# A change to a kernel

A Trainium2 kernel in raw Bass. Each change is traced through the code before it is run; then its result is given, and at the end why.

## The inputs

The reference program's inputs, by name, type and shape:

~~~text
x: float32 [6250, 256]
src: int32 [206250]
dst: int32 [206250]
edge_weight1: float32 [206250, 1]
L0_gnn_W1: float32 [256, 256]
L0_gnn_b1: float32 [256]
L0_gnn_W2: float32 [256, 256]
L0_gnn_b2: float32 [256]
L0_ffn_router_w: float32 [8, 256]
L0_ffn_w1: float32 [8, 256, 256]
L0_ffn_b1: float32 [8, 256]
L0_ffn_w2: float32 [8, 256, 256]
L0_ffn_b2: float32 [8, 256]
~~~

## The kernel

This version passes the check below. Parts that the changes do not touch are left out, as marked.

~~~python
import concourse.bass as bass
from concourse import mybir
from contextlib import ExitStack
F32 = mybir.dt.float32
F16 = mybir.dt.float16
I32 = mybir.dt.int32
ALU = mybir.AluOpType
ACT = mybir.ActivationFunctionType
AX = mybir.AxisListType.X
P = 128
D = 256
HALF = D // P
N_NODES = 6250
N_EDGES = 206250
EXPERTS = 8
TILES = -(-N_NODES // P)
# ... lines 17 to 20 left out
GROUPS_PER_STEP = 3
STEPS = TILES
CHUNKS_PER_STEP = GROUP * GROUPS_PER_STEP
CHUNKS = STEPS * CHUNKS_PER_STEP
GROUPS = STEPS * GROUPS_PER_STEP
CHUNKS_PAD = CHUNKS + GROUP
# ... lines 27 to 31 left out
BATCH = 7
# ... lines 33 to 37 left out
PARTS = GROUPS // PART
# ... lines 39 to 47 left out
def gnn_ffn_kernel(nc, x, src, dst, weight, gnn_w1, gnn_b1, gnn_w2, gnn_b2,
                   router, moe_w1, moe_b1, moe_w2, moe_b2, out):
    ctx = ExitStack()
    with ctx:
# ... lines 52 to 54 left out
        def sem(name):
            if name not in semaphores:
                semaphores[name] = ctx.enter_context(nc.semaphore(name))
            return semaphores[name]
        table_1 = nc.dram_tensor("table_1", [NODES, D], F32, kind="Internal").ap()
# ... lines 60 to 66 left out
        w_edge = sb("w_edge", [P, CHUNKS_PAD])
        idx = sb("idx", [P, 2, GROUPS_PER_STEP, GROUP], I32)
        base_f = sb("base_f", [P, GROUPS + 1])
        base_i = sb("base_i", [P, GROUPS + 1], I32)
# ... lines 71 to 77 left out
        router_sb = sb("router_sb", [P, HALF, EXPERTS])
        moe_w1_sb = sb("moe_w1_sb", [P, EXPERTS, HALF, D])
        moe_w2_sb = sb("moe_w2_sb", [P, EXPERTS, HALF, D])
        moe_b1_sb = sb("moe_b1_sb", [P, EXPERTS * HALF])
        moe_b2_sb = sb("moe_b2_sb", [EXPERTS, D])
# ... lines 83 to 90 left out
        setup_ctx = ExitStack()
        def tmp(name, shape, dt=F32, within=setup_ctx):
            return within.enter_context(nc.sbuf_tensor(name, shape, dt))
        dst_i = tmp("dst_i", [P, CHUNKS_PAD], I32)
        extent = tmp("extent", [P, 2, GROUPS + 1])
        extent_all = tmp("extent_all", [P, 2, GROUPS + 1])
        span = tmp("span", [P, GROUPS + 1])
        span_max = tmp("span_max", [P, 1])
        span_i = tmp("span_i", [P, 1], I32)
        slack = tmp("slack", [P, GROUPS + 1])
        slack_min = tmp("slack_min", [P, 1])
        tile_due = tmp("tile_due", [P, GROUPS + 3])
        zeros = tmp("zeros", [P, P], F16)
        iota_lo = tmp("iota_lo", [P, LO], F16)
        iota_hi = tmp("iota_hi", [P, HI], F16)
        deg_root = tmp("deg_root", [P, TILES])
        stats = tmp("stats", [P, TILES, 6])
        mean = tmp("mean", [P, TILES])
        var = tmp("var", [P, TILES])
# ... lines 110 to 115 stand in the diff
        s_extent = sem("extent_ready")
        s_extent_all = sem("extent_reduced")
        s_var = sem("variance_ready")
        s_std = sem("deviation_ready")
# ... lines 120 to 126 stand in the diff
                chain[0] += 1
                ins.then_inc(s_chain_v, 1)
            dve.wait_ge(s_chain_v, chain[0])
        with nc.Block() as block:
            @block.sync
            def _(sp):
                sp.dma_start(dst_i[:], dst).then_inc(s_edge, 16)
# ... lines 134 to 140 stand in the diff
            def _(act):
                act.dma_start(w1_sb[:], gnn_w1.rearrange("(k p) n -> p k n", p=P)).then_inc(s_wt, 16)
                act.dma_start(b1_sb[:], gnn_b1.partition_broadcast(P)).then_inc(s_wt, 16)
                act.dma_start(w2_sb[:], gnn_w2.rearrange("(k p) n -> p k n", p=P)).then_inc(s_wt, 16)
                act.dma_start(b2_sb[:], gnn_b2.partition_broadcast(P)).then_inc(s_wt, 16)
                act.dma_start(router_sb[:], router.rearrange("(k p) n -> p k n", p=P)).then_inc(s_moe, 16)
                act.dma_start(moe_b1_sb[:], moe_b1).then_inc(s_moe, 16)
                act.dma_start(moe_b2_sb[:], moe_b2).then_inc(s_moe, 16)
            @block.gpsimd
            def _(pool):
                def iota_of(out, pattern, base=0, per_partition=0):
                    nc.gpsimd.iota(out, pattern=pattern, base=base, channel_multiplier=per_partition,
                                   allow_small_or_imprecise_dtypes=True).then_inc(s_const, 1)
                iota_of(tile_due[:], [[P, STEPS + 1], [0, GROUPS_PER_STEP]], base=-P)
                nc.gpsimd.memset(eps[:], EPS).then_inc(s_const, 1)
                iota_of(iota[:], [[1, P]])
                iota_of(iota_lo[:], [[1, LO]])
                iota_of(iota_hi[:], [[1, HI]])
                nc.gpsimd.memset(zeros[:], 0.0).then_inc(s_const, 1)
# ... lines 160 to 168 left out
            def _(dve):
# ... lines 170 to 176 left out
                dve_steps(dve,
                          nc.vector.tensor_tensor(span[:], extent_all[:, 0, :], extent_all[:, 1, :], ALU.add),
                          nc.vector.tensor_scalar(base_f[:], extent_all[:, 0, :], -1.0, None, ALU.mult))
                dve_steps(dve,
                          nc.vector.tensor_reduce(span_max[:], span[:, 0:GROUPS], AX, ALU.max),
                          nc.vector.tensor_copy(base_i[:], base_f[:]),
                          nc.vector.tensor_tensor(slack[:], base_f[:], tile_due[:, 1:GROUPS + 2], ALU.subtract))
                dve_steps(dve,
                          nc.vector.tensor_copy(span_i[:], span_max[:]),
                          nc.vector.tensor_reduce(slack_min[:], slack[:, 0:GROUPS], AX, ALU.min))
# ... lines 187 to 191 left out
                dve_steps(dve,
                          nc.vector.tensor_scalar(choice_i[:, 0:1], span_i[:], 1.0, None, ALU.add),
                          nc.vector.tensor_tensor(choice_i[:, 1:2], slack_min[:], span_max[:], ALU.mult))
        def norm_factors_dve(dve):
            dve.wait_ge(s_x, PASSES * 16)
            with dve.Fori(0, PASSES) as it:
# ... lines 198 to 203 left out
            nc.vector.tensor_tensor(mean[:], mean_even, mean_odd, ALU.add).then_inc(s_factor, 1)
            nc.vector.tensor_tensor(gap[:], mean_even, mean_odd, ALU.subtract).then_inc(s_factor, 1)
            nc.vector.tensor_tensor(var[:], squares_even, squares_odd, ALU.add).then_inc(s_factor, 1)
# ... lines 207 to 211 left out
            nc.vector.scalar_tensor_tensor(var[:], gap[:], 0.25, var[:], ALU.mult, ALU.add).then_inc(s_var, 1)
# ... lines 213 to 233 left out
        def degrees_of_windows(temporary):
# ... lines 235 to 240 left out
            base_hi_i = tmp_("base_high_i", [P, GROUPS + 1], I32)
            base_hi = tmp_("base_high", [P, GROUPS + 1], F32)
            low_hot = tmp_("low_hot", [P, PARTS_PER_PASS, PART * GROUP, LOW], F16)
            high_hot = tmp_("high_hot", [P, PARTS_PER_PASS, PART * GROUP, HIGHS], F16)
            blocks = tmp_("count_blocks", [LOWS, GROUPS, BLOCK], F16)
# ... lines 246 to 250 left out
            sets = [(0, P), (P, GROUPS)]
# ... lines 252 to 263 left out
            with nc.Block() as block:
# ... lines 265 to 272 left out
                def _(dve):
# ... lines 274 to 282 left out
                    nc.vector.tensor_tensor(hi_h[:].rearrange("p (g c) -> p g c", c=GROUP),
                                            digit_i[:].rearrange("p (g c) -> p g c", c=GROUP),
                                            bc(base_hi[:].unsqueeze(2), [P, GROUPS + 1, GROUP]),
# ... lines 286 to 290 left out
                    with dve.Fori(0, PARTS // PARTS_PER_PASS) as it:
# ... lines 292 to 300 left out
                    nc.vector.tensor_tensor(dst_rel[:].rearrange("p (g c) -> p g c", c=GROUP),
                                            dst_f[:].rearrange("p (g c) -> p g c", c=GROUP),
                                            bc(base_f[:].unsqueeze(2), [P, GROUPS + 1, GROUP]), ALU.subtract)
# ... lines 304 to 317 left out
                def _(act):
                    with act.Fori(0, PARTS // PARTS_PER_PASS) as it:
# ... lines 320 to 337 left out
                def _(pe):
# ... lines 339 to 344 left out
                    with pe.Fori(0, PARTS // PARTS_PER_PASS) as it:
# ... lines 346 to 379 left out
        def degrees_of_edges(temporary):
# ... lines 381 to 385 left out
            onehot_lo = tmp_("onehot_lo", [P, GROUPS_PER_STEP, GROUP, LO], F16)
            onehot_hi = tmp_("onehot_hi", [P, GROUPS_PER_STEP, GROUP, HI], F16)
# ... lines 388 to 395 left out
            with nc.Block() as block:
# ... lines 397 to 412 left out
                def _(dve):
# ... lines 414 to 422 left out
                    with dve.Fori(0, STEPS) as it:
                        for j in range(GROUPS_PER_STEP):
                            dve.wait_ge(s_used, it * GROUPS_PER_STEP + j + 1)
# ... lines 426 to 437 left out
                def _(pe):
                    pe.sem_inc(s_used, GROUPS_PER_STEP)
                    nc.tensor.matmul(bank[3][0:LO, 0:HI], zeros[:, 0:LO], zeros[:, 0:HI], start=True, stop=False)
                    with pe.Fori(0, STEPS) as it:
                        for j in range(GROUPS_PER_STEP):
                            pe.wait_ge(s_hot, (it * GROUPS_PER_STEP + j) * 2 + 2)
# ... lines 444 to 459 left out
        place = sb("place", [P, GROUPS_PER_STEP, GROUP, WINDOW])
# ... lines 461 to 463 left out
        comb_t = sb("comb_t", [EXPERTS, P])
        def write_first_table():
# ... lines 466 to 472 left out
            with nc.Block() as block:
                @block.sync
                def _(sp):
                    with sp.Fori(0, PASSES) as it:
                        tiles = bass.ds(it * BATCH, BATCH)
                        sp.wait_ge(s_g, it * BATCH + (BATCH + 2))
                        sp.dma_start(table_1_tiles[:, tiles, :], rows[:, tiles, :]).then_inc(s_store, 16)
# ... lines 480 to 484 left out
                def _(act):
# ... lines 486 to 488 left out
                    with act.Fori(0, PASSES) as it:
# ... lines 490 to 497 left out
                def _(pe):
# ... lines 499 to 509 left out
                    with pe.Fori(0, PASSES) as it:
# ... lines 511 to 522 left out
                def _(dve):
                    with dve.Fori(0, PASSES) as it:
                        for j in range(BATCH):
                            t = it * BATCH + j
                            dve.wait_ge(s_h, t + 1)
                            nc.vector.scalar_tensor_tensor(row(t), b1_sb[:], dinv[:, bass.ds(t, 1)],
                                                           bank[3 + j % 2][:, 0:D], ALU.mult, ALU.add)\
                                .then_inc(s_g, 1)
        def windows(tag):
            s_window = sem(f"windows_{tag}")
            def make(dve):
                nc.vector.tensor_copy(base_i[:], base_f[:]).then_inc(s_window, 1)
                nc.vector.tensor_tensor(dst_rel[:].rearrange("p (g c) -> p g c", c=GROUP),
                                        dst_f[:].rearrange("p (g c) -> p g c", c=GROUP),
                                        bc(base_f[:].unsqueeze(2), [P, GROUPS + 1, GROUP]),
# ... lines 538 to 540 left out
        def edge_sums(tag, table, layer):
            s_idx = [sem(f"indices_{tag}{j}") for j in range(GROUPS_PER_STEP)]
            s_row = [sem(f"rows_gathered_{tag}{j}") for j in range(GROUPS_PER_STEP)]
            s_last = [sem(f"last_rows_gathered_{tag}{j}") for j in range(GROUPS_PER_STEP)]
# ... lines 545 to 551 left out
            def sp_indices(sp, it, j, n):
                sp.wait_ge(s_sum, n + 1)
                sp.dma_start(idx[:, layer, j, :], src[:, bass.ds(it * CHUNKS_PER_STEP + j * GROUP, GROUP)])\
                    .then_inc(s_idx[j], 16)
# ... lines 556 to 564 left out
            def dve_place(dve, it, j, n):
                c = it * CHUNKS_PER_STEP + j * GROUP
                slot = place[:, j % GROUPS_PER_STEP]
# ... lines 568 to 572 left out
                nc.vector.tensor_tensor(slot, slot, bc(w_edge[:, bass.ds(c, GROUP)].unsqueeze(2),
                                                       [P, GROUP, WINDOW]), ALU.mult).then_inc(s_place, 1)
            def dve_add(dve, it, j, n):
                first = dve.value_load(base_i[0:1, bass.ds(it * GROUPS_PER_STEP + j, 1)], min_val=0, max_val=NODES)
# ... lines 577 to 579 left out
                nc.vector.tensor_tensor(window, window, bank[1][:, 0:HALF * WINDOW]
                                        .rearrange("p (k n) -> p k n", k=HALF), ALU.add).then_inc(s_add, 1)
            def act_copy(act, n):
                act.wait_ge(s_sum, n + 1 + GROUPS_PER_STEP)
                nc.scalar.activation(sum_rows[:], bank[0][0:WINDOW, 0:D], ACT.Copy).then_inc(s_copy, 1)
# ... lines 585 to 601 left out
            def wait_added(eng, n):
                eng.wait_ge(s_add, n + 2)
            parts = Parts()
            parts.sp_indices = sp_indices
            parts.sp_first_indices = sp_first_indices
            parts.pool_gather = pool_gather
            parts.dve_place = dve_place
            parts.dve_add = dve_add
            parts.act_copy = act_copy
            parts.pe_sum = pe_sum
            parts.pe_transpose = pe_transpose
            parts.wait_added = wait_added
            parts.s_add = s_add
            parts.s_row = s_row
            parts.s_last = s_last
            parts.s_sum = s_sum
            parts.s_turn = s_turn
            return parts
        def sum_edges_in_rounds(tag, table, layer, rounds):
            make_windows = windows(tag)
            e = edge_sums(tag, table, layer)
            s_next = sem(f"next_round_{tag}")
            with nc.Block() as block:
# ... lines 625 to 630 stand in the diff
                    pe.sem_inc(e.s_sum, GROUPS_PER_STEP)
            with nc.Fori(0, rounds) as rnd:
                with nc.Block() as block:
                    def steps(eng):
                        with eng.Fori(0, STEPS) as it:
                            for j in range(GROUPS_PER_STEP):
                                step = rnd * STEPS + it
                                yield it, j, step, step * GROUPS_PER_STEP + j
                    @block.sync
                    def _(sp):
                        for it, j, step, n in steps(sp):
                            e.sp_indices(sp, it, j, n)
                    @block.gpsimd
                    def _(pool):
                        for it, j, step, n in steps(pool):
                            e.pool_gather(pool, j, step)
                    @block.vector
                    def _(dve):
                        for it, j, step, n in steps(dve):
                            e.dve_place(dve, it, j, n)
                            e.dve_add(dve, it, j, n)
                        nc.vector.tensor_scalar(base_i[:], base_i[:], float(WINDOW), float(NODES), ALU.add,
                                                ALU.min).then_inc(s_next, 1)
                        nc.vector.tensor_scalar(dst_rel[:], dst_rel[:], -float(WINDOW), None, ALU.add)\
# ... lines 655 to 658 left out
                    def _(act):
                        for it, j, step, n in steps(act):
                            e.act_copy(act, n)
                    @block.tensor
                    def _(pe):
                        for it, j, step, n in steps(pe):
                            e.pe_sum(pe, it, j, n)
                            e.pe_transpose(pe, n)
                with nc.Block() as block:
                    @block.gpsimd
                    def _(pool):
                        pool.dma_reset()
                        for j in range(GROUPS_PER_STEP):
                            pool.sem_clear(e.s_row[j])
                            pool.sem_clear(e.s_last[j])
        def second_table():
            relu_t, biased, table_row, own_row, summed = [buf_a[:, i, :] for i in range(5)]
# ... lines 676 to 696 left out
            def dve_own(dve, m):
                dve.wait_ge(s_own_t, m + 1)
                nc.vector.tensor_tensor(summed.rearrange("p (k n) -> p k n", k=HALF),
                                        bank[4][:, 0:D].rearrange("p (k n) -> p k n", k=HALF),
                                        agg[:, :, bass.ds(m * P, P)], ALU.add).then_inc(s_summed, 1)
            def act_relu(act, m):
                act.wait_ge(s_summed, m + 1)
                nc.scalar.activation(relu_t, summed, ACT.Relu).then_inc(s_relu, 1)
# ... lines 705 to 710 left out
            def dve_bias(dve, m):
                dve.wait_ge(s_u, m + 1)
                nc.vector.scalar_tensor_tensor(biased, bank[2][:, 0:D], dinv[:, bass.ds(m, 1)], b2_sb[:],
                                               ALU.mult, ALU.add).then_inc(s_v, 1)
# ... lines 715 to 739 left out
            parts.act_relu = act_relu
# ... lines 741 to 748 left out
        def expert_tiles():
# ... lines 750 to 752 left out
            logits_p, comb_t_p, bias_p = bank[3][:, 0:EXPERTS], bank[3][0:EXPERTS, P:2 * P], bank[3][:, D:2 * D]
# ... lines 754 to 784 left out
            def chain_restart(dve):
                dve.sem_clear(s_chain)
                chain[0] = 0
# ... lines 788 to 791 left out
            def credits(pe):
                pe.wait_ge(s_moe, 16 * EXPERT_WEIGHTS)
# ... lines 794 to 796 left out
            def sp_load(sp, m, first=False):
                if not first:
                    sp.wait_ge(s_x1, m)
                sp.dma_start(x_in, x[bass.ds(m * P, P), :]).then_inc(s_x, 16)
            def act_relu(act, m, first=False):
                if not first:
                    act.wait_ge(s_rows, m)
                nc.scalar.activation(relu_t.rearrange("p (k n) -> p k n", k=HALF),
                                     agg[:, :, bass.ds(m * P, P)], ACT.Relu).then_inc(s_relu, 1)
            def pe_rows(pe, m):
                pe.wait_ge(s_relu, m + 1)
                for k in range(HALF):
                    last = nc.tensor.transpose(rows_p[:, k * P:(k + 1) * P], relu_t[:, k * P:(k + 1) * P], ident[:])
                last.then_inc(s_rows, 1)
            def dve_residual(dve, m):
                dve.wait_ge(s_rows, m + 1)
                dve.wait_ge(s_x, m * 16 + 16)
                nc.vector.scalar_tensor_tensor(x1, rows_p, dinv[:, bass.ds(m, 1)], x_in, ALU.mult,
                                               ALU.add).then_inc(s_x1, 1)
                dve.wait_ge(s_x1, m + 1)
                step(dve, nc.vector.bn_stats(mstat, x1))
                nc.vector.bn_aggr(mv, mstat).then_inc(s_var, 1)
            def act_std(act, m):
                act.wait_ge(s_var, m + 1)
                nc.scalar.activation(inv_std, mv[:, 1:2], ACT.Sqrt, bias=eps[:, 0:1]).then_inc(s_std, 1)
            def dve_normalise(dve, m, first=False):
                dve.wait_ge(s_std, m + 1)
                step(dve, nc.vector.reciprocal(inv_std, inv_std))
                step(dve, nc.vector.scalar_tensor_tensor(neg_mean, mv[:, 0:1], -1.0, inv_std, ALU.mult, ALU.mult))
                if not first:
                    dve.wait_ge(s_yt, m)
                nc.vector.tensor_scalar(y, x1, inv_std, neg_mean, ALU.mult, ALU.add).then_inc(s_y, 1)
                dve.wait_ge(s_y, m + 1)
                step(dve, nc.vector.tensor_tensor(x1_y, x1, y, ALU.add))
            def pe_y(pe, m, first=False):
                pe.wait_ge(s_y, m + 1)
                if not first:
                    pe.wait_ge(s_yt_sb, m)
                for k in range(HALF):
                    last = nc.tensor.transpose(y_t_p[:, k * P:(k + 1) * P], y[:, k * P:(k + 1) * P], ident[:])
                last.then_inc(s_yt, 1)
            def act_y_t(act, t):
                act.wait_ge(s_yt, t + 1)
                act.wait_ge(s_hid, t * EXPERTS + 1)
                nc.scalar.activation(y_t, y_t_p, ACT.Copy).then_inc(s_yt_sb, 1)
            def pe_logits(pe, t):
                pe.wait_ge(s_yt_sb, t + 1)
                for k in range(HALF):
                    last = nc.tensor.matmul(logits_p, y_t[:, k * P:(k + 1) * P], router_sb[:, k, :],
                                            start=(k == 0), stop=(k == 1))
                last.then_inc(s_logit, 1)
            def dve_logit_max(dve, t):
                dve.wait_ge(s_logit, t + 1)
                nc.vector.tensor_reduce(neg_max, logits_p, AX, ALU.max, negate=True).then_inc(s_nmax, 1)
            def act_exp(act, t):
                act.wait_ge(s_nmax, t + 1)
                nc.scalar.activation(prob, logits_p, ACT.Exp, bias=neg_max, accum_out=exp_sum).then_inc(s_exp, 1)
            def dve_combine(dve, t):
                dve.wait_ge(s_exp, t + 1)
                step(dve, nc.vector.reciprocal(exp_inv, exp_sum))
                step(dve, nc.vector.tensor_scalar(prob, prob, exp_inv, None, ALU.mult))
                step(dve, nc.vector.max(top_p, prob))
                step(dve, nc.vector.max_index(top_u[:], top_p, prob))
                step(dve, nc.vector.tensor_copy(top_i, top_u[:]))
                step(dve, nc.vector.tensor_tensor(pair_sum, top_p[:, 0:1], top_p[:, 1:2], ALU.add))
                step(dve, nc.vector.tensor_scalar(pair_sum, pair_sum, 1e-12, None, ALU.max))
                step(dve, nc.vector.reciprocal(pair_inv, pair_sum))
                step(dve, nc.vector.tensor_scalar(top_w, top_p[:, 0:2], pair_inv, None, ALU.mult))
                step(dve, nc.vector.tensor_scalar(comb_0, iota[:, 0:EXPERTS], top_i[:, 0:1], top_w[:, 0:1],
                                                  ALU.is_equal, ALU.mult))
                step(dve, nc.vector.tensor_scalar(comb_1, iota[:, 0:EXPERTS], top_i[:, 1:2], top_w[:, 1:2],
                                                  ALU.is_equal, ALU.mult))
                nc.vector.tensor_tensor(comb, comb_0, comb_1, ALU.add).then_inc(s_comb, 1)
            def pe_combine_t(pe, t):
                pe.wait_ge(s_comb, t + 1)
                nc.tensor.transpose(comb_t_p, comb, ident[:]).then_inc(s_comb_t, 1)
            def act_combine_t(act, t):
                act.wait_ge(s_comb_t, t + 1)
                nc.scalar.activation(comb_t[:], comb_t_p, ACT.Copy).then_inc(s_comb_sb, 1)
            def pe_bias(pe, t):
                pe.wait_ge(s_comb_sb, t + 1)
                nc.tensor.matmul(bias_p, comb_t[:], moe_b2_sb[:], start=True, stop=True).then_inc(s_bias, 1)
            def dve_total(dve, t):
                dve.wait_ge(s_bias, t + 1)
                step(dve, nc.vector.tensor_tensor(total, bias_p, x1_y, ALU.add))
            def pe_hidden(pe, t, e):
                for f in range(HALF):
                    for k in range(HALF):
                        last = nc.tensor.matmul(hidden_p[e % 2][:, f * P:(f + 1) * P],
                                                moe_w1_sb[:, e, k, f * P:(f + 1) * P],
                                                y_t[:, k * P:(k + 1) * P], start=(k == 0), stop=(k == 1))
                last.then_inc(s_hid, 1)
            def act_gelu(act, t, e):
                act.wait_ge(s_hid, t * EXPERTS + e + 2)
                act.wait_ge(s_exp_y, t * EXPERTS + e + 1)
                for k in range(HALF):
                    nc.scalar.activation(hidden[e % 2][:, k * P:(k + 1) * P],
                                         hidden_p[e % 2][:, k * P:(k + 1) * P], ACT.Gelu,
                                         bias=moe_b1_sb[:, e * HALF + k:e * HALF + k + 1]).then_inc(s_gelu, 1)
            def pe_expert(pe, t, e):
                pe.wait_ge(s_gelu, (t * EXPERTS + e) * HALF + HALF)
                pe.wait_ge(s_acc, t * EXPERTS + e + 1)
                for f in range(HALF):
                    last = nc.tensor.matmul(expert_p[e % 2], hidden[e % 2][:, f * P:(f + 1) * P],
                                            moe_w2_sb[:, e, f, :], start=(f == 0), stop=(f == 1))
                last.then_inc(s_exp_y, 1)
            def dve_expert(dve, t, e):
                dve.wait_ge(s_exp_y, t * EXPERTS + e + 3)
                dve.wait_ge(s_acc, t * EXPERTS + e + 2)
                nc.vector.scalar_tensor_tensor(total, expert_p[e % 2], comb[:, e:e + 1], total,
                                               ALU.mult, ALU.add).then_inc(s_acc, 1)
            def act_store(act, t):
                act.wait_ge(s_acc, (t + 1) * EXPERTS + 2)
                act.dma_start(out[bass.ds(t * P, P), :], total).then_inc(s_store, 16)
            def dve_stored(dve, t):
                dve.wait_ge(s_store, t * 16 + 16)
            parts = Parts()
            parts.chain_restart = chain_restart
            parts.credits = credits
            parts.sp_load = sp_load
            parts.act_relu = act_relu
            parts.pe_rows = pe_rows
            parts.dve_residual = dve_residual
            parts.act_std = act_std
            parts.dve_normalise = dve_normalise
            parts.pe_y = pe_y
            parts.act_y_t = act_y_t
            parts.pe_logits = pe_logits
            parts.dve_logit_max = dve_logit_max
            parts.act_exp = act_exp
            parts.dve_combine = dve_combine
            parts.pe_combine_t = pe_combine_t
            parts.act_combine_t = act_combine_t
            parts.pe_bias = pe_bias
            parts.dve_total = dve_total
            parts.pe_hidden = pe_hidden
            parts.act_gelu = act_gelu
            parts.pe_expert = pe_expert
            parts.dve_expert = dve_expert
            parts.act_store = act_store
            parts.dve_stored = dve_stored
            return parts
        def second_table_alone():
            m_ = second_table()
            with nc.Block() as block:
                @block.sync
                def _(sp):
                    m_.sp_own(sp, 0, first=True)
                    with sp.Fori(1, TILES) as m:
                        m_.sp_own(sp, m)
                @block.scalar
                def _(act):
                    with act.Fori(0, TILES) as m:
                        m_.act_relu(act, m)
                        m_.act_row(act, m)
                        m_.act_stored(act, m)
                @block.vector
                def _(dve):
                    with dve.Fori(0, TILES) as m:
                        m_.dve_own(dve, m)
                        m_.dve_bias(dve, m)
                        m_.dve_self_loops(dve, m)
                @block.tensor
                def _(pe):
                    with pe.Fori(0, TILES) as m:
                        m_.pe_own(pe, m)
# ... lines 963 to 1038 stand in the diff
            m_ = second_table()
            with nc.Block() as block:
                @block.sync
                def _(sp):
                    for it in range(2):
                        for j in range(GROUPS_PER_STEP):
                            e.sp_indices(sp, it, j, group_number(it, j))
                    m_.sp_own(sp, 0, first=True)
                    with sp.Fori(2, STEPS) as it:
                        e.sp_indices(sp, it, 0, group_number(it, 0))
                        e.sp_indices(sp, it, 1, group_number(it, 1))
                        m_.sp_own(sp, it - 1)
                        e.sp_indices(sp, it, 2, group_number(it, 2))
                    m_.sp_own(sp, TILES - 1)
                    for j in range(GROUPS_PER_STEP):
                        next_layer.sp_first_indices(sp, j)
                @block.gpsimd
                def _(pool):
                    with pool.Fori(0, STEPS) as it:
                        for j in range(GROUPS_PER_STEP):
                            e.pool_gather(pool, j, it)
                @block.vector
                def _(dve):
# ... lines 1062 to 1067 stand in the diff
                        group(0, j)
                    with dve.Fori(1, STEPS) as it:
                        group(it, 0)
                        group(it, 1)
                        e.wait_added(dve, group_number(it, 1))
                        m_.dve_own(dve, it - 1)
                        group(it, 2)
                        m_.dve_bias(dve, it - 1)
                        m_.dve_self_loops(dve, it - 1)
                    e.wait_added(dve, GROUPS - 1)
                    m_.dve_own(dve, TILES - 1)
                    m_.dve_bias(dve, TILES - 1)
                    m_.dve_self_loops(dve, TILES - 1)
                @block.scalar
                def _(act):
                    for j in range(GROUPS_PER_STEP):
                        e.act_copy(act, j)
                    with act.Fori(1, STEPS) as it:
                        e.act_copy(act, group_number(it, 0))
                        e.act_copy(act, group_number(it, 1))
                        m_.act_relu(act, it - 1)
                        e.act_copy(act, group_number(it, 2))
                        m_.act_row(act, it - 1)
                        m_.act_stored(act, it - 1)
                    m_.act_relu(act, TILES - 1)
                    m_.act_row(act, TILES - 1)
                    m_.act_stored(act, TILES - 1)
                @block.tensor
                def _(pe):
                    def group(it, j):
                        e.pe_sum(pe, it, j, group_number(it, j))
                        e.pe_transpose(pe, group_number(it, j))
                    def row(m):
                        m_.pe_product(pe, m)
                        m_.pe_transpose(pe, m)
                        m_.pe_self_loops_done(pe, m)
                    pe.sem_inc(e.s_sum, GROUPS_PER_STEP)
                    for j in range(GROUPS_PER_STEP):
                        group(0, j)
                    with pe.Fori(1, STEPS) as it:
                        group(it, 0)
                        group(it, 1)
                        m_.pe_own(pe, it - 1)
                        group(it, 2)
                        row(it - 1)
                    m_.pe_own(pe, TILES - 1)
# ... lines 1114 to 1134 stand in the diff
                        for j in range(GROUPS_PER_STEP):
# ... lines 1136 to 1254 stand in the diff
            first_layer_beside_table(layer_1, layer_2)
            second_layer_beside_experts(layer_2)
        with nc.Else():
            sum_edges_in_rounds("layer_1", table_1, 0, rounds)
            second_table_alone()
            sum_edges_in_rounds("layer_2", table_2, 1, rounds)
            experts_alone()
def lay_out(x, src, dst, edge_weight1, L0_gnn_W1, L0_gnn_b1, L0_gnn_W2, L0_gnn_b2,
           L0_ffn_router_w, L0_ffn_w1, L0_ffn_b1, L0_ffn_w2, L0_ffn_b2):
    import numpy as np
    def by_partition(edges, fill):
        flat = np.full(CHUNKS_PAD * P, fill, edges.dtype)
        flat[:N_EDGES] = edges
        return flat.reshape(CHUNKS_PAD, P).T
    x = np.asarray(x)
    x_pad = np.zeros((TILES_PAD * P, D), x.dtype)
    x_pad[:N_NODES] = x
    b1 = np.asarray(L0_ffn_b1).reshape(EXPERTS * HALF, P).T
    ins = {
# ... lines 1274 to 1276 left out
        "weight": by_partition(np.asarray(edge_weight1)[:, 0], 0),
# ... lines 1278 to 1294 left out
~~~

## The check

Each version is built for the chip and then run in the instruction-level simulator with its race detector on. The run must end, and the outputs must be finite and agree with the reference within bounds. A version can fail by a data race, a semaphore race, a deadlock, NaN or inf, wrong values, a read of memory that it has not written, or a refusal by the build. The simulator fills memory that was never written with NaN and refuses most reads of bytes that still belong to an earlier tile.

## Change 1, to the kernel above

~~~diff
--- before.py
+++ after.py
@@ -110,6 +110,7 @@
         gap = tmp("gap", [P, TILES])
         s_edge = sem("edges_loaded")
         s_wt = sem("weights_loaded")
+        s_weight = sem("edge_weights_loaded")
         s_moe = sem("expert_weights_loaded")
         s_x = sem("x_loaded")
         s_const = sem("constants_ready")
@@ -120,7 +121,7 @@
         s_chain_v = sem("vector_step")
         s_chain_g = sem("gpsimd_step")
         WEIGHTS = 4
-        EXPERT_WEIGHTS = 6
+        EXPERT_WEIGHTS = 5
         chain = [0]
         def dve_steps(dve, *instructions):
             for ins in instructions:
@@ -134,7 +135,7 @@
                 for i in range(PASSES):
                     t = slice(i * BATCH, (i + 1) * BATCH)
                     sp.dma_start(rows[:, t, :], x_tiles[:, t, :]).then_inc(s_x, 16)
-                sp.dma_start(w_edge[:], weight).then_inc(s_moe, 16)
+                sp.dma_start(w_edge[:], weight).then_inc(s_weight, 16)
                 sp.dma_start(moe_w1_sb[:], moe_w1.rearrange("e (k p) n -> p e k n", p=P)).then_inc(s_moe, 16)
                 sp.dma_start(moe_w2_sb[:], moe_w2.rearrange("e (k p) n -> p e k n", p=P)).then_inc(s_moe, 16)
             @block.scalar
@@ -625,6 +626,7 @@
                 @block.vector
                 def _(dve):
                     make_windows(dve)
+                    dve.wait_ge(s_weight, 16)
                     dve.sem_inc(e.s_add, 1)
                 @block.tensor
                 def _(pe):
@@ -963,76 +965,106 @@
                         m_.pe_product(pe, m)
                         m_.pe_transpose(pe, m)
                         m_.pe_self_loops_done(pe, m)
-        def act_tile(act, x_, t):
-            x_.act_y_t(act, t)
-            x_.act_exp(act, t)
-            x_.act_relu(act, t + 1)
-            x_.act_gelu(act, t, 0)
+        def act_part_0(act, x_, m):
+            x_.act_y_t(act, m)
+            x_.act_exp(act, m)
+            x_.act_gelu(act, m, 0)
+        def act_part_1(act, x_, t):
             x_.act_gelu(act, t, 1)
+            x_.act_gelu(act, t, 2)
             x_.act_combine_t(act, t)
-            x_.act_gelu(act, t, 2)
             x_.act_gelu(act, t, 3)
             x_.act_gelu(act, t, 4)
-            x_.act_std(act, t + 1)
-            x_.act_gelu(act, t, 5)
-            x_.act_gelu(act, t, 6)
-            x_.act_gelu(act, t, 7)
-            x_.act_store(act, t)
-        def dve_tile(dve, x_, t):
+        def act_part_2(act, x_, t, m):
+            if t is not None:
+                x_.act_gelu(act, t, 5)
+            if m is not None:
+                x_.act_relu(act, m, first=t is None)
+            if t is not None:
+                x_.act_gelu(act, t, 6)
+            if m is not None:
+                x_.act_std(act, m)
+            if t is not None:
+                x_.act_gelu(act, t, 7)
+                x_.act_store(act, t)
+        def dve_part_0(dve, x_, m):
+            x_.dve_logit_max(dve, m)
             x_.chain_restart(dve)
-            x_.dve_logit_max(dve, t)
-            x_.dve_combine(dve, t)
+            x_.dve_combine(dve, m)
+        def dve_part_1(dve, x_, t):
             x_.dve_total(dve, t)
-            x_.dve_expert(dve, t, 0)
-            x_.dve_expert(dve, t, 1)
-            x_.dve_residual(dve, t + 1)
-            x_.dve_expert(dve, t, 2)
-            x_.dve_expert(dve, t, 3)
-            x_.dve_normalise(dve, t + 1)
-            for e in range(4, EXPERTS):
+            for e in (0, 1, 2):
                 x_.dve_expert(dve, t, e)
-            x_.dve_stored(dve, t)
-        def pe_tile(pe, x_, t):
-            x_.pe_logits(pe, t)
-            x_.pe_hidden(pe, t, 0)
-            x_.pe_hidden(pe, t, 1)
-            x_.pe_rows(pe, t + 1)
+        def dve_part_2(dve, x_, t, m):
+            if t is not None:
+                x_.dve_expert(dve, t, 3)
+                x_.dve_expert(dve, t, 4)
+            if m is not None:
+                x_.dve_residual(dve, m)
+            if t is not None:
+                x_.dve_expert(dve, t, 5)
+            if m is not None:
+                x_.dve_normalise(dve, m, first=t is None)
+            if t is not None:
+                x_.dve_expert(dve, t, 6)
+                x_.dve_expert(dve, t, 7)
+                x_.dve_stored(dve, t)
+        def pe_part_0(pe, x_, m):
+            x_.pe_logits(pe, m)
+            x_.pe_hidden(pe, m, 0)
+            x_.pe_hidden(pe, m, 1)
+            x_.pe_expert(pe, m, 0)
+        def pe_part_1(pe, x_, t):
+            x_.pe_hidden(pe, t, 2)
+            x_.pe_expert(pe, t, 1)
             x_.pe_combine_t(pe, t)
-            x_.pe_expert(pe, t, 0)
             x_.pe_bias(pe, t)
-            for e in range(2, EXPERTS):
-                x_.pe_hidden(pe, t, e)
-                x_.pe_expert(pe, t, e - 1)
-                if e == 6:
-                    x_.pe_y(pe, t + 1)
-            x_.pe_expert(pe, t, EXPERTS - 1)
+            x_.pe_hidden(pe, t, 3)
+            x_.pe_expert(pe, t, 2)
+            x_.pe_hidden(pe, t, 4)
+        def pe_part_2(pe, x_, t, m):
+            if t is not None:
+                x_.pe_expert(pe, t, 3)
+                x_.pe_hidden(pe, t, 5)
+                x_.pe_expert(pe, t, 4)
+            if m is not None:
+                x_.pe_rows(pe, m)
+            if t is not None:
+                x_.pe_hidden(pe, t, 6)
+                x_.pe_expert(pe, t, 5)
+                x_.pe_hidden(pe, t, 7)
+                x_.pe_expert(pe, t, 6)
+            if m is not None:
+                x_.pe_y(pe, m, first=t is None)
+            if t is not None:
+                x_.pe_expert(pe, t, 7)
         def experts_alone():
             x_ = expert_tiles()
             with nc.Block() as block:
+                def tiles(eng, part_0, part_1, part_2):
+                    part_2(eng, x_, None, 0)
+                    part_0(eng, x_, 0)
+                    with eng.Fori(0, TILES - 1) as t:
+                        part_1(eng, x_, t)
+                        part_2(eng, x_, t, t + 1)
+                        part_0(eng, x_, t + 1)
+                    part_1(eng, x_, TILES - 1)
+                    part_2(eng, x_, TILES - 1, None)
                 @block.sync
                 def _(sp):
                     x_.sp_load(sp, 0, first=True)
-                    with sp.Fori(0, TILES) as t:
-                        x_.sp_load(sp, t + 1)
+                    with sp.Fori(1, TILES) as m:
+                        x_.sp_load(sp, m)
                 @block.scalar
                 def _(act):
-                    x_.act_relu(act, 0, first=True)
-                    x_.act_std(act, 0)
-                    with act.Fori(0, TILES) as t:
-                        act_tile(act, x_, t)
+                    tiles(act, act_part_0, act_part_1, act_part_2)
                 @block.vector
                 def _(dve):
-                    x_.dve_residual(dve, 0)
-                    x_.dve_normalise(dve, 0, first=True)
-                    with dve.Fori(0, TILES) as t:
-                        dve_tile(dve, x_, t)
+                    tiles(dve, dve_part_0, dve_part_1, dve_part_2)
                 @block.tensor
                 def _(pe):
                     x_.credits(pe)
-                    x_.pe_rows(pe, 0)
-                    x_.pe_y(pe, 0, first=True)
-                    with pe.Fori(0, TILES) as t:
-                        pe_tile(pe, x_, t)
+                    tiles(pe, pe_part_0, pe_part_1, pe_part_2)
         def group_number(it, j):
             return it * GROUPS_PER_STEP + j
         def first_layer_beside_table(e, next_layer):
@@ -1062,6 +1094,7 @@
                     def group(it, j):
                         e.dve_place(dve, it, j + 1, group_number(it, j + 1))
                         e.dve_add(dve, it, j, group_number(it, j))
+                    dve.wait_ge(s_weight, 16)
                     dve.sem_inc(e.s_add, 1)
                     e.dve_place(dve, 0, 0, 0)
                     for j in range(GROUPS_PER_STEP):
@@ -1114,21 +1147,41 @@
                     row(TILES - 1)
         def second_layer_beside_experts(e):
             x_ = expert_tiles()
-            LEAD = 2
             with nc.Block() as block:
+                def steps(eng, group, prepare_waits, part_0, part_1, part_2):
+                    for j in range(GROUPS_PER_STEP):
+                        group(0, j)
+                    group(1, 0)
+                    group(1, 1)
+                    prepare_waits(1)
+                    part_2(eng, x_, None, 0)
+                    group(1, 2)
+                    part_0(eng, x_, 0)
+                    with eng.Fori(2, STEPS) as it:
+                        group(it, 0)
+                        part_1(eng, x_, it - 2)
+                        group(it, 1)
+                        prepare_waits(it)
+                        part_2(eng, x_, it - 2, it - 1)
+                        group(it, 2)
+                        part_0(eng, x_, it - 1)
+                    part_1(eng, x_, TILES - 2)
+                    prepare_waits(None)
+                    part_2(eng, x_, TILES - 2, TILES - 1)
+                    part_0(eng, x_, TILES - 1)
+                    part_1(eng, x_, TILES - 1)
+                    part_2(eng, x_, TILES - 1, None)
                 @block.sync
                 def _(sp):
-                    with sp.Fori(1, LEAD) as it:
-                        for j in range(GROUPS_PER_STEP):
-                            e.sp_indices(sp, it, j, group_number(it, j))
+                    for j in range(GROUPS_PER_STEP):
+                        e.sp_indices(sp, 1, j, group_number(1, j))
                     x_.sp_load(sp, 0, first=True)
-                    with sp.Fori(LEAD, STEPS) as it:
+                    with sp.Fori(2, STEPS) as it:
                         e.sp_indices(sp, it, 0, group_number(it, 0))
                         e.sp_indices(sp, it, 1, group_number(it, 1))
                         x_.sp_load(sp, it - 1)
                         e.sp_indices(sp, it, 2, group_number(it, 2))
-                    with sp.Fori(TILES - LEAD, TILES) as t:
-                        x_.sp_load(sp, t + 1)
+                    x_.sp_load(sp, TILES - 1)
                 @block.gpsimd
                 def _(pool):
                     with pool.Fori(0, STEPS) as it:
@@ -1136,119 +1189,27 @@
                             e.pool_gather(pool, j, it)
                 @block.scalar
                 def _(act):
-                    for n in range(LEAD * GROUPS_PER_STEP):
-                        e.act_copy(act, n)
-                    e.wait_added(act, LEAD * GROUPS_PER_STEP - 1)
-                    x_.act_relu(act, 0, first=True)
-                    x_.act_std(act, 0)
-                    with act.Fori(LEAD, STEPS) as it:
-                        t = it - LEAD
-                        x_.act_y_t(act, t)
-                        e.act_copy(act, group_number(it, 0))
-                        x_.act_exp(act, t)
-                        x_.act_gelu(act, t, 0)
-                        x_.act_gelu(act, t, 1)
-                        x_.act_gelu(act, t, 2)
-                        x_.act_combine_t(act, t)
-                        e.act_copy(act, group_number(it, 1))
-                        x_.act_gelu(act, t, 3)
-                        x_.act_gelu(act, t, 4)
-                        e.wait_added(act, group_number(it, 1))
-                        x_.act_relu(act, it - 1)
-                        x_.act_gelu(act, t, 5)
-                        x_.act_std(act, it - 1)
-                        e.act_copy(act, group_number(it, 2))
-                        x_.act_gelu(act, t, 6)
-                        x_.act_gelu(act, t, 7)
-                        x_.act_store(act, t)
-                    e.wait_added(act, GROUPS - 1)
-                    with act.Fori(TILES - LEAD, TILES) as t:
-                        act_tile(act, x_, t)
+                    def group(it, j):
+                        e.act_copy(act, group_number(it, j))
+                    def wait_tile_summed(it):
+                        e.wait_added(act, GROUPS - 1 if it is None else group_number(it, 1))
+                    steps(act, group, wait_tile_summed, act_part_0, act_part_1, act_part_2)
                 @block.vector
                 def _(dve):
-                    def place_next(it, j):
+                    def group(it, j):
                         e.dve_place(dve, it, j + 1, group_number(it, j + 1))
-                    def add(it, j):
                         e.dve_add(dve, it, j, group_number(it, j))
                     dve.sem_inc(e.s_add, 1)
                     e.dve_place(dve, 0, 0, 0)
-                    with dve.Fori(0, LEAD) as it:
-                        for j in range(GROUPS_PER_STEP):
-                            place_next(it, j)
-                            add(it, j)
-                    x_.dve_residual(dve, 0)
-                    x_.dve_normalise(dve, 0, first=True)
-                    with dve.Fori(LEAD, STEPS) as it:
-                        t = it - LEAD
-                        x_.chain_restart(dve)
-                        place_next(it, 0)
-                        x_.dve_logit_max(dve, t)
-                        add(it, 0)
-                        x_.dve_combine(dve, t)
-                        x_.dve_total(dve, t)
-                        x_.dve_expert(dve, t, 0)
-                        x_.dve_expert(dve, t, 1)
-                        place_next(it, 1)
-                        x_.dve_expert(dve, t, 2)
-                        add(it, 1)
-                        x_.dve_expert(dve, t, 3)
-                        x_.dve_expert(dve, t, 4)
-                        x_.dve_residual(dve, it - 1)
-                        place_next(it, 2)
-                        x_.dve_normalise(dve, it - 1)
-                        x_.dve_expert(dve, t, 5)
-                        add(it, 2)
-                        x_.dve_expert(dve, t, 6)
-                        x_.dve_expert(dve, t, 7)
-                        x_.dve_stored(dve, t)
-                    with dve.Fori(TILES - LEAD, TILES) as t:
-                        dve_tile(dve, x_, t)
+                    steps(dve, group, lambda it: None, dve_part_0, dve_part_1, dve_part_2)
                 @block.tensor
                 def _(pe):
-                    def summed(it, j):
+                    def group(it, j):
                         e.pe_sum(pe, it, j, group_number(it, j))
-                    def transposed(it, j):
                         e.pe_transpose(pe, group_number(it, j))
                     pe.sem_inc(e.s_sum, GROUPS_PER_STEP)
                     x_.credits(pe)
-                    with pe.Fori(0, LEAD) as it:
-                        for j in range(GROUPS_PER_STEP):
-                            summed(it, j)
-                            transposed(it, j)
-                    x_.pe_rows(pe, 0)
-                    x_.pe_y(pe, 0, first=True)
-                    with pe.Fori(LEAD, STEPS) as it:
-                        t = it - LEAD
-                        summed(it, 0)
-                        x_.pe_logits(pe, t)
-                        x_.pe_hidden(pe, t, 0)
-                        x_.pe_hidden(pe, t, 1)
-                        transposed(it, 0)
-                        x_.pe_expert(pe, t, 0)
-                        x_.pe_hidden(pe, t, 2)
-                        x_.pe_expert(pe, t, 1)
-                        x_.pe_combine_t(pe, t)
-                        x_.pe_bias(pe, t)
-                        summed(it, 1)
-                        x_.pe_hidden(pe, t, 3)
-                        x_.pe_expert(pe, t, 2)
-                        transposed(it, 1)
-                        x_.pe_hidden(pe, t, 4)
-                        x_.pe_expert(pe, t, 3)
-                        x_.pe_hidden(pe, t, 5)
-                        x_.pe_expert(pe, t, 4)
-                        x_.pe_rows(pe, it - 1)
-                        summed(it, 2)
-                        x_.pe_hidden(pe, t, 6)
-                        x_.pe_expert(pe, t, 5)
-                        transposed(it, 2)
-                        x_.pe_hidden(pe, t, 7)
-                        x_.pe_expert(pe, t, 6)
-                        x_.pe_y(pe, it - 1)
-                        x_.pe_expert(pe, t, 7)
-                    with pe.Fori(TILES - LEAD, TILES) as t:
-                        pe_tile(pe, x_, t)
-        write_first_table()
+                    steps(pe, group, lambda it: None, pe_part_0, pe_part_1, pe_part_2)
         with nc.If(spread == 1):
             layer_1 = edge_sums("layer_1", table_1, 0)
             layer_2 = edge_sums("layer_2", table_2, 1)
~~~

### Trace

1. The diff, hunk by hunk.
 - A semaphore `s_weight` ("edge_weights_loaded") is added.
 - `EXPERT_WEIGHTS` goes from 6 to 5.
 - The `w_edge` load increments `s_weight` in place of `s_moe`.
 - In the rounds path the vector setup block waits `s_weight >= 16`.
 - `act_tile`, `dve_tile` and `pe_tile` are replaced by parts 0, 1 and 2 per engine. `experts_alone` runs them through `tiles`.
 - `first_layer_beside_table` gains the same `s_weight` wait before its first placement.
 - `second_layer_beside_experts` is rebuilt on `steps`. The SP loads, ACT, DVE and PE bodies follow.
 - The tail of the last hunk removes the line `write_first_table()`, which stood just before `with nc.If(spread == 1)`.

2. Does the `s_moe` count still fit? ACT increments it for `router_sb`, `moe_b1_sb` and `moe_b2_sb`, and SP for `moe_w1_sb` and `moe_w2_sb`. That is 5 x 16 = 80. `credits` waits for `16 * EXPERT_WEIGHTS` = 80, the full count, so all five have landed. One DMA alone feeds `s_weight`, and both waits ask for its full 16. The Trainium skill's DMA page says that only the full increment means that the data landed, and that holds here. Both waits precede every printed `dve_place` of layer 1, and layer 2 comes later on the same engine. This closes.

3. Can the new tile order deadlock at the first tile? In the prologue ACT runs `act_relu(0, first=True)`. PE `pe_rows(0)` waits `s_relu` 1, and DVE `dve_residual(0)` waits `s_rows` 1 and `s_x` 16. ACT `act_std(0)` waits `s_var` 1, and DVE normalises on `s_std` 1. PE `pe_y(0)` waits `s_y` 1. Part 0 follows: ACT copies `y_t`, PE runs logits and raises `s_logit`, DVE takes the maximum, and ACT runs exp. PE issues hidden 0 and 1, ACT gelu 0, PE expert 0. Each wait has its producer earlier in the other queue, so no cycle forms.

4. A middle tile, t = 20, m = 21. The starting credits are in lines left out, but the waits fit one on `s_hid` and two each on `s_exp_y` and `s_acc`.
 - Gelu 1 needs hidden 1, issued in part 0. Gelu 2 needs hidden 2 and expert 0.
 - PE issues hidden 2, then expert 1, which needs only gelu 1. `pe_combine_t`, `act_combine_t` and `pe_bias` follow, and DVE then runs `dve_total` and expert 0.
 - PE expert 2 waits `s_acc` 20*8+3 = 163. This is met by the 161st accumulation, that of expert 0. Hidden 3 precedes expert 2 and overwrites `hidden_p[1]`, whose reader gelu 1 was awaited by expert 1.
 - In part 2 ACT gelu 5 needs `s_hid` 167 (hidden 5) and `s_exp_y` 166 (expert 3). Both are issued by PE before `pe_rows(21)`. `act_relu(21)` follows gelu 5, so `pe_rows` is met.
 - DVE takes experts 3 and 4, the residual, then expert 5. PE issues expert 5 after `pe_rows` and needs gelu 5 only. ACT gelu 6 needs hidden 6 and expert 4, and then `act_std(21)` has `s_var`. `pe_y(21)` stands after expert 6. DVE normalises before its own expert 6, with expert 5 already available. No cycle.

5. Does `chain_restart` agree with the unrolled counts? The prologue's residual and normalise use the chain from 0. Part 0 clears it after the logit maximum and the combine takes 11 steps. The loop body enters with 11, `dve_total` makes 12, the residual and normalise steps continue, and part 0 clears again and leaves 11. Entry and exit values match, and every earlier step was waited for by DVE itself. The clear is safe.

6. Is `y_t` or bank 3 overwritten early? `act_y_t(21)` waits `s_hid` 21*8+1 = 169, so all hidden matmuls of tile 20 have finished reading `y_t`. `pe_logits(21)` writes bank 3 after `s_yt_sb`, which follows DVE's normalise of tile 21, which follows `dve_total(20)`, the reader of `bias_p`. The combine transpose waits `s_comb`, which follows the exp that reads `logits_p`. These close.

7. Loop edges with TILES = 49. `steps` runs it = 2..48: part 1 on 0..46, part 2 on (46, 47) last, part 0 on 47. The tail handles 47 and 48. SP loads tile 0, 1..47 in the loop, then 48. `tiles` covers 0..48 likewise. ACT waits for added groups before each `act_relu`: at it = 2, `wait_added` asks for 5 + 2 additions plus credit, past the groups of the previous tile. The last uses `GROUPS - 1`. The coverage is complete.

8. What follows from the removed `write_first_table()`? Its printed body holds `sp.dma_start(table_1_tiles[:, tiles, :], rows[:, tiles, :])`, fed by `scalar_tensor_tensor(row(t), b1_sb[:], dinv..., bank[3 + j % 2]...)`. `table_1` is declared `kind="Internal"`, so no input fills it. The removed line was the call between the definitions and the branch. The new text has the definition `def write_first_table():` and no printed call. No hunk adds another.

9. Does another printed writer fill `table_1`? `edge_sums("layer_1", table_1, 0)` and `sum_edges_in_rounds("layer_1", table_1, 0, rounds)` take it as the table to gather from. The second-table code is for `table_2`. Both branches of the `If` therefore gather unwritten rows, with 49 x 3 groups in the first. The gather's own lines are left out, but its table argument is plain.

10. Where does this surface? The simulator fills unwritten memory with NaN. The gathered rows enter `pe_sum` against `place`. A NaN row times a zero of the one-hot placement is still NaN, so `bank[0]` is NaN for a whole window. `act_copy` moves it to `sum_rows` and `dve_add` adds it to `agg`. No race is needed and no schedule avoids it. Waits hidden in the removed function, such as one for `s_wt`, are also gone; those lines are left out, so a race on `w2_sb` is only possible.

11. Weighing. The reordered tile schedule, the counts and the edge-weight wait all close. The missing producer of `table_1` is certain in both branches, and is met at the first gather of layer 1. An unwritten read is the cause, and it shows itself as the NaN fill reaching the sums. The forecast is NaN, with a reported unwritten read as the nearest alternative.

Verdict before the run: it produces NaN or inf (chance of passing: 4 in 100).

### Result

The version produced NaN or inf.

~~~text
NonfiniteError: table_1 has 32768 nan elements, 100% of the runs that the gather moves
~~~

## Trying a fix

Step 8 found this fault: change 1 deletes the call `write_first_table()`. The message names `table_1`; its 32768 elements equal P x D = 128 x 256, and all are NaN. The call must stand again before the `If` that opens with `layer_1 = edge_sums("layer_1", table_1, 0)`, where it serves both branches.

~~~diff
--- before.py
+++ after.py
@@ -1211,4 +1211,5 @@
                     x_.credits(pe)
                     steps(pe, group, lambda it: None, pe_part_0, pe_part_1, pe_part_2)
+        write_first_table()
         with nc.If(spread == 1):
             layer_1 = edge_sums("layer_1", table_1, 0)
~~~

The call fills `table_1` before either branch gathers from it and brings back any waits held in the function's left-out lines. It adds no new buffer or semaphore over the passing kernel. The remaining risk is a fault that the NaN hid: a left-out wait that still expects `w_edge` on `s_moe`, or a race in the new tile order. The printed counts, the entry value 11 of the chain and the readers of bank 3 all close, so a pass is likely. Chance of passing: 91 in 100.

The patched version passed the check.

The run confirms that the restored call cures the missing table while the new tile order, `s_weight` and the lower count stay; it was not run on a chip. Nothing is given up. The forecast's "no new buffer or semaphore" holds for the call, but change 1 itself adds `s_weight`. Its left-out wait on `s_moe` was a guess, and the passing run shows no such fault. No run tested a hunk of the reordering alone.

## Why change 1 failed

The deciding rule comes from the stated check: the simulator fills never-written memory with NaN. A function that is only defined emits no instruction, so its store is not part of the program. Before the change, the bare call in front of the `If` protected both arms.

A chip would be harmed too (not run): the code shows the first table is never computed, so the sums would be built from whatever that DRAM held.

The trace in hindsight. The forecast of the trace was right. Steps 8 and 9 decided it, and they hold.

Step 4 is false in "which needs only gelu 1": `pe_expert` also waits `s_acc` 162. It is false again in "needs gelu 5 only": that one also waits `s_acc` 166. Both are met.

Step 7 is false in "asks for 5 + 2 additions plus credit": group 7 gives a wait of 9, so 8 additions plus one credit.

Step 11's "reaching the sums" is false, and so is step 10's path through `bank[0]`, `sum_rows` and `agg` as the place where the fault surfaces: the message stops at the gather.

Step 4 inferred the credits from the waits, since the lines that give them are left out. The body of `step`, on which step 5 rests, is left out too. Step 10's `w2_sb` race was a guess; the patched version calls the function again, and whether it waits for `s_wt` stands in left-out lines. The patched version's pass supports the reordered schedule in the simulator only.

To carry over. When a large rewrite replaces the end of one function, check that a bare call just after it, before the code that consumes its result, still stands. For an `Internal` DRAM tensor, confirm that the writer is called and not only defined.
